# A change to a kernel

A Trainium2 kernel in raw Bass. Each change is traced through the code before it is run; then its result is given, and at the end why.

## The inputs

From the reference program:

~~~python
kernel_name = 'mk_perceiver_d2_seqx_r4_ae4c87'
~~~

The reference program's inputs, by name, type and shape:

~~~text
x: float32 [32, 64, 256]
ctx_1024: float32 [32, 256, 256]
mask_1x1xSxS2_ik1: int32 [1, 1, 64, 256]
L0_xattn_ln1_g: float32 [256]
L0_xattn_ln1_b: float32 [256]
L0_xattn_ln2_g: float32 [256]
L0_xattn_ln2_b: float32 [256]
L0_xattn_Wq: float32 [256, 1024]
L0_xattn_Wkv: float32 [256, 2048]
L0_xattn_Wo: float32 [1024, 256]
L0_attn_Wq: float32 [256, 256]
L0_attn_bq: float32 [256]
L0_attn_Wk: float32 [256, 256]
L0_attn_bk: float32 [256]
L0_attn_Wv: float32 [256, 256]
L0_attn_bv: float32 [256]
L0_attn_gamma: float32 [256]
L0_attn_beta: float32 [256]
L0_ffn_w_gate: int32 [768, 256]
L0_ffn_w_up: int32 [768, 256]
L0_ffn_w_down: int32 [256, 768]
L1_xattn_Wq: float32 [256, 256]
L1_xattn_bq: float32 [256]
L1_xattn_Wk: float32 [256, 256]
L1_xattn_bk: float32 [256]
L1_xattn_Wv: float32 [256, 256]
L1_xattn_bv: float32 [256]
L1_xattn_Wo: float32 [256, 256]
L1_xattn_bo: float32 [256]
L1_attn_ln_w: float32 [256]
L1_attn_ln_b: float32 [256]
L1_attn_Wi: float32 [64, 256]
L1_attn_bi: float32 [64]
L1_attn_Wf: float32 [64, 256]
L1_attn_bf: float32 [64]
L1_attn_Wz: float32 [64, 256]
L1_attn_bz: float32 [64]
L1_attn_Wo: float32 [64, 256]
L1_attn_bo: float32 [64]
L1_attn_Wp: float32 [256, 64]
L1_attn_bp: float32 [256]
L1_ffn_Wr: float32 [256, 8]
L1_ffn_br: float32 [8]
L1_ffn_W1: float32 [8, 256, 1024]
L1_ffn_b1: float32 [8, 1024]
L1_ffn_W2: float32 [8, 1024, 256]
L1_ffn_b2: float32 [8, 256]
~~~

## The kernel

This version passes the check below. Parts that the changes do not touch are left out, as marked.

~~~python
from contextlib import ExitStack
import concourse.bass as bass
from concourse import mybir
F32 = mybir.dt.float32
F32R = mybir.dt.float32r
I32 = mybir.dt.int32
ALU = mybir.AluOpType
ACT = mybir.ActivationFunctionType
AX = mybir.AxisListType
P = 128
D = 256
KD = D // P
B = 32
S = 64
S2 = 256
T = B * S
NT = T // P
CH = 512
NCH = T // CH
EPS = 1e-5
PASSES = ((0, 0), (0, 1), (1, 0))
def rows(w):
    return w.rearrange("(k p) n -> p k n", p=P)
def column(v):
    return v.rearrange("(k p) -> p k", p=P)
def everywhere(v):
    return v.partition_broadcast(P)
class Tools:
    def __init__(self, nc, ctx, stage):
        self.nc, self.ctx, self.stage = nc, ctx, stage
    def sb(self, name, shape, dt=F32):
        return self.ctx.enter_context(self.nc.sbuf_tensor(f"{self.stage}_{name}", shape, dt))
class Sem:
    def __init__(self, sem):
        self.sem, self.n = sem, 0
    def give(self, ins):
        ins.then_inc(self.sem, 1)
        self.n += 1
        return self.n
# ... lines 40 to 50 left out
class TileStats:
    PER = 4
    def __init__(self, tools, stats, rstd_ready, tag, double=False, minus=False):
        self.raw = tools.sb("ts_raw" + tag, [P, NT, 6])
        self.tmp = tools.sb("ts_tmp" + tag, [P, 5, NT])
        self.mean = tools.sb("ts_mean" + tag, [P, NT])
        self.vareps = tools.sb("ts_var" + tag, [P, NT])
        self.rstd = tools.sb("ts_rstd" + tag, [P, NT])
        self.half = tools.sb("ts_half" + tag, [P, NT])
        self.stats, self.rstd_ready = stats, rstd_ready
        self.steps = self.PER + 7
        self.half_sum = -0.5 if minus else 0.5
        self.gain, self.bias = (1.0 + EPS, EPS * EPS) if double else (1.0, EPS)
        self.first = 0
    def goes_on(self, stats, rstd_ready, first):
        self.stats, self.rstd_ready, self.first = stats, rstd_ready, first
    def row(self, dve, src, t):
        dve.bn_stats(self.raw[:, t, :], src).then_inc(self.stats, 1)
    def close(self, dve, c):
        at = slice(c * self.PER, (c + 1) * self.PER)
        base = (c - self.first) * self.steps + self.PER
        raw, tmp = self.raw[:, at, :], self.tmp[:, :, at]
        dve.wait_ge(self.stats, base)
        dve.tensor_tensor(tmp[:, 0, :], raw[:, :, 1], raw[:, :, 4], ALU.add).then_inc(self.stats, 1)
        dve.tensor_tensor(tmp[:, 1, :], raw[:, :, 1], raw[:, :, 4], ALU.subtract).then_inc(self.stats, 1)
        dve.tensor_tensor(tmp[:, 2, :], raw[:, :, 2], raw[:, :, 5], ALU.add).then_inc(self.stats, 1)
        dve.wait_ge(self.stats, base + 3)
        dve.tensor_scalar(self.mean[:, at], tmp[:, 0, :], self.half_sum, None, ALU.mult).then_inc(self.stats, 1)
        dve.tensor_tensor(tmp[:, 3, :], tmp[:, 1, :], tmp[:, 1, :], ALU.mult).then_inc(self.stats, 1)
        dve.tensor_scalar(tmp[:, 4, :], tmp[:, 2, :], self.gain / D, self.bias, ALU.mult, ALU.add).then_inc(self.stats, 1)
        dve.wait_ge(self.stats, base + 6)
        dve.scalar_tensor_tensor(out=self.vareps[:, at], in0=tmp[:, 3, :], scalar=0.25 * self.gain, in1=tmp[:, 4, :],
                                 op0=ALU.mult, op1=ALU.add).then_inc(self.stats, 1)
    def setup(self, pool, made):
        pool.memset(self.half[:, :], -0.5).then_inc(made, 1)
    def power(self, pool, c):
        at = slice(c * self.PER, (c + 1) * self.PER)
        pool.wait_ge(self.stats, (c - self.first + 1) * self.steps)
        pool.tensor_tensor(self.rstd[:, at], self.vareps[:, at], self.half[:, at], ALU.pow).then_inc(self.rstd_ready, 1)
    def apply(self, dve, out, src, t):
        return dve.tensor_scalar(out, src, self.mean[:, t:t + 1], self.rstd[:, t:t + 1], ALU.subtract, ALU.mult)
class Ahead:
    HID = 768
    CHUNKS = 3
    def __init__(self, nc, ctx):
        tools = Tools(nc, ctx, "ahead")
        self.wq, self.wkv = tools.sb("wq", [P, KD, D]), tools.sb("wkv", [P, KD, 2 * D])
        self.bq = tools.sb("bq", [P, KD])
        self.room = tools.sb("room", [P, 3 * KD * self.HID])
        self.norm = TileStats(tools, None, None, "ahead", minus=True)
        self.shift = tools.sb("shift", [P, NT])
# ... lines 102 to 104 left out
        return self.room[:, 2 * KD * self.HID:].rearrange("p (h n) -> p h n", n=D)
    def power_and_shift(self, pool, ready, c):
        norm, at = self.norm, slice(c * NT // NCH, (c + 1) * NT // NCH)
# ... lines 108 to 113 stand in the diff
    PER = NT // NCH
    with ExitStack() as ctx:
        tools = Tools(nc, ctx, "body")
        sem = lambda name: k.stage_sem("body_" + name)
        norm_l, shift_l, wq, wkv, bq = k.ahead.norm, k.ahead.shift, k.ahead.wq, k.ahead.wkv, k.ahead.bq
        norm_l.goes_on(sem("l_stats"), sem("l_rstd"), Ahead.CHUNKS)
        norm_y = TileStats(tools, sem("y_stats"), sem("y_rstd"), "y")
        norm_f = TileStats(tools, sem("f_stats"), sem("f_rstd"), "f", minus=True)
# ... lines 122 to 130 left out
        mask = tools.sb("mask", [P, P])
# ... lines 132 to 134 left out
        wf, wdf = k.ahead.weights_up(), k.ahead.weights_down()
        wgu, wd = tools.sb("wgu", [P, 2, KD, 2, HID], F32R), tools.sb("wd", [P, 2, NH, D], F32R)
        fn = tools.sb("fn", [P, PER, D])
# ... lines 138 to 144 stand in the diff
        state_psum, state_ready = sem("state_psum"), sem("state_ready")
        ctx_psum, den_step, ctx_step, y_ready = sem("ctx_psum"), sem("den_step"), sem("ctx_step"), sem("y_ready")
# ... lines 147 to 150 left out
        h_hi, h_lo, down_psum, x_done = sem("h_hi"), sem("h_lo"), sem("down_psum"), sem("x_done")
        gate_bank, up_bank, down_bank, kv_bank, st_bank, ctx_bank = (banks[0], banks[1], banks[2:4], banks[4], banks[5:7],
                                                                     banks[7])
        block = ctx.enter_context(nc.Block())
        @block.sync
        def _(sp):
            sp.dma_start(bkv[:, 0:D], everywhere(w["L0_attn_bk"])).then_inc(loads, 16)
# ... lines 158 to 172 stand in the diff
                pool.wait_ge(norm_f.rstd_ready, c + 1)
                pool.tensor_tensor(shift_f[:, at], norm_f.mean[:, at], norm_f.rstd[:, at], ALU.mult).then_inc(f_shift, 1)
            def add_beta(c):
                pool.wait_ge(l_xn, PER * (c + 1))
                at = slice(c * PER, (c + 1) * PER)
                pool.tensor_tensor(x_sb[:, at, :], x_sb[:, at, :], beta[:, :].unsqueeze(1).to_broadcast([P, PER, D]),
                                   ALU.add).then_inc(x_beta, 1)
            def hidden_low(c, h):
                n = c * NH + h
                pool.wait_ge(h_hi, n + 1)
                pool.tensor_tensor(ht[:, 1, h, :], hf[:, n % 2, :], ht[:, 0, h, :].bitcast(F32),
                                  ALU.subtract).then_inc(h_lo, 1)
            pool.wait_ge(loads, 64)
            add_beta(0)
            norm_y.power(pool, 0)
            shift_of_ffn(0)
            for c in range(1, NCH):
                add_beta(c)
                for h in range(PER):
# ... lines 192 to 203 stand in the diff
                pe.wait_ge(l_xn, PER * (c + 1))
                if c >= 1:
# ... lines 206 to 319 left out
        def _(act):
            def rows_apply(c):
                if c == Ahead.CHUNKS:
                    act.wait_ge(l_shift, 1)
                for i in range(PER):
                    t = PER * c + i
                    act.activation(xn[:, c % 2, i, :], x_sb[:, t, :], ACT.Identity, bias=shift_l[:, t:t + 1],
                                   scale=norm_l.rstd[:, t:t + 1]).then_inc(l_xn, 1)
# ... lines 328 to 394 left out
        def _(dve):
# ... lines 396 to 415 left out
            def contexts(t):
# ... lines 417 to 423 left out
                for m in range(KD):
                    dve.tensor_tensor(ctxn[:, t % 2, m * P:(m + 1) * P].rearrange("p (h d) -> p h d", d=16),
                                      src[:, m, 0:P].rearrange("p (h d) -> p h d", d=16),
                                      rden[:, t % 2, m * 8:(m + 1) * 8].unsqueeze(2).to_broadcast([P, 8, 16]),
                                      ALU.mult).then_inc(ctx_step, 1)
# ... lines 429 to 434 left out
            def scale_rows(c):
                dve.wait_ge(norm_y.rstd_ready, c + 1)
                dve.wait_ge(x_beta, c + 1)
                for i in range(PER + 2):
                    t = PER * c + i
                    if i < PER:
                        dve.scalar_tensor_tensor(out=y[:, i, :], in0=y[:, i, :], scalar=norm_y.mean[:, t:t + 1],
                                                 in1=gamma[:, :], op0=ALU.subtract, op1=ALU.mult).then_inc(scaled, 1)
                    if 1 <= i <= PER:
                        dve.wait_ge(scaled, t)
                        dve.scalar_tensor_tensor(out=x_sb[:, t - 1, :], in0=y[:, i - 1, :], scalar=norm_y.rstd[:, t - 1:t],
                                                 in1=x_sb[:, t - 1, :], op0=ALU.mult, op1=ALU.add).then_inc(x_lin, 1)
# ... lines 447 to 450 left out
            def rows_stats(c):
                for i in range(PER):
                    norm_l.row(dve, x_sb[:, PER * c + i, :], PER * c + i)
            def ffn_low(c):
                for half in range(2):
                    dve.wait_ge(f_hi, 2 * c + half + 1)
                    cols = lambda a: ft[:, a, :, half * 2 * P:(half + 1) * 2 * P]
                    dve.tensor_tensor(cols(1), st_bank[half][:, :].rearrange("p (k n) -> p k n", k=KD),
                                      cols(0).bitcast(F32), ALU.subtract).then_inc(f_lo, 1)
            def hidden(c, h):
# ... lines 461 to 466 left out
                dve.tensor_tensor(hf[:, n % 2, :], silu[:, n % 2, :], up_bank[:, :], ALU.mult).then_inc(h_done, 1)
            def residual(c, i):
# ... lines 469 to 474 stand in the diff
            for kd in range(KD):
                dve.wait_ge(gu_hi, kd + 1)
                dve.tensor_tensor(wgu[:, 1, kd], wf[:, kd], wgu[:, 0, kd].bitcast(F32), ALU.subtract).then_inc(gu_lo, 1)
# ... lines 478 to 484 stand in the diff
                    t = PER * c + i
                    if c >= 1:
# ... lines 487 to 494 left out
                        y_row(t - 1)
                    if i == 0 and c + 1 == Ahead.CHUNKS:
# ... lines 497 to 502 stand in the diff
                    hidden(c - 1, NH - 1)
                scale_rows(c)
# ... lines 505 to 507 left out
                if c + 1 < NCH:
# ... lines 509 to 511 left out
                ffn_low(c)
                if c >= 1:
# ... lines 514 to 522 stand in the diff
    MASKED = 1e20
    N, SEG, FORGET = 64, CH // 2, -1e30
    E, F = 8, 1024
    NF = F // P
    STEPS = NCH * NF
    BISECTIONS = 25
    THRESH = 1e-9
    HALF_B = B // 2
# ... lines 531 to 537 stand in the diff
            rows_a = Tools(nc, inner, "rows").sb("a", [P, NCH, 2, KD, CH])
        xt = tools.sb("xt", [P, NCH, 2, KD, CH], F32R)
        with ExitStack() as inner:
            raw0 = Tools(nc, inner, "raw0").sb("w", [P, 2, KD * F])
        lo0 = tools.sb("lo0", [P, 2, KD * F], F32R)
        with ExitStack() as inner:
            q_bd = Tools(nc, inner, "q").sb("bd", [P, B, KD, 2, S])
        hi0 = tools.sb("hi0", [P, 2, KD * F], F32R)
        with ExitStack() as inner:
# ... lines 547 to 556 left out
        part = lambda n: room[:, n * KD * CH:(n + 1) * KD * CH]
# ... lines 558 to 560 left out
        kept = room[:, :].rearrange("p (t d) -> p t d", d=D)
        xn_a = lambda t: rows_a[:, t // 4, 0].rearrange("p k n -> p (k n)")[:, t % 4 * D:(t % 4 + 1) * D]
# ... lines 563 to 573 stand in the diff
            kt = att.sb("kt", [P, 2, KD, S2])
            vz = att.sb("vz", [P, 2, 2, KD, R, 2 * W32])
            ones = att.sb("ones", [P, 2 * W32])
            mark = att.sb("mark", [P, 4])
            sc = att.sb("sc", [P, KD, R, S2])
            low = att.sb("low", [P, KD, R])
            p = att.sb("p", [P, KD, R, S2])
# ... lines 581 to 588 stand in the diff
        acc = moe.sb("acc", [P, NT, D])
        hi1 = moe.sb("hi1", [P, 2, KD * F], F32R)
        b2 = moe.sb("b2", [P, E, D])
        xs, dif, sq = (moe.sb(n, [P, NT, E]) for n in ("xs", "dif", "sq"))
        top, tau, dm, tau_m, f_lo, f_m, inc = (moe.sb(n, [P, NT]) for n in
                                               ("top", "tau", "dm", "tau_m", "f_lo", "f_m", "inc"))
        raw, hi, lo = (raw0, raw1), (hi0, hi1), (lo0, lo1)
        def w1(par, a):
# ... lines 597 to 604 stand in the diff
        k_psum, k_done, v_psum, v_done = sem("k_psum"), sem("k_done"), sem("v_psum"), sem("v_done")
        s_psum, s_low, p_ready, pt_psum, pt_done = sem("s_psum"), sem("s_low"), sem("p_ready"), sem("pt_psum"), sem("pt_done")
# ... lines 607 to 609 left out
        r_const = sem("r_const")
# ... lines 611 to 617 left out
        y_psum, y_read, x_step, x_done, stored = sem("y_psum"), sem("y_read"), sem("x_step"), sem("x_done"), sem("stored")
# ... lines 619 to 631 left out
        side_place = {u: n for n, u in enumerate(side_order)}
        def side_of(kind, c, j):
            return banks[7] if side_place[kind, c, j] < len(in_slot) else banks[1]
# ... lines 635 to 637 left out
        block = ctx.enter_context(nc.Block())
        @block.sync
# ... lines 640 to 663 stand in the diff
                sp.dma_start(wr[:, :, :], rows(w["L1_ffn_Wr"])).then_inc(late_loads, 16)
                for g, n in enumerate("ifzo"):
# ... lines 666 to 668 left out
            for g, n in enumerate("ifzo"):
                sp.dma_start(wg[:, :, g, :], rows(w[f"L1_attn_W{n}"])).then_inc(late_loads, 16)
# ... lines 671 to 675 left out
            def load_weights(e):
# ... lines 677 to 679 left out
                if e >= 2:
                    sp.wait_ge(y_psum, NCH * (e - 1))
# ... lines 682 to 686 left out
            for i in range(2, NT):
                context(i)
# ... lines 689 to 694 left out
            for c in range(NCH):
                sp.wait_ge(x_done, 4 * c + 4)
                sp.dma_start(out.rearrange("(t p) d -> p t d", p=P)[:, 4 * c:4 * c + 4, :],
# ... lines 698 to 722 stand in the diff
                ins.then_inc(c_lo, 1)
            def output_bias(t):
                pool.wait_ge(r_xn, t + 1)
                pool.tensor_tensor(x_sb[:, t, :], x_sb[:, t, :], bp[:, :], ALU.add).then_inc(x_bp, 1)
            def low_half(g):
# ... lines 728 to 736 stand in the diff
                if b % 2 == 0 and b // 2 + 1 < NT:
                    split_keys(b // 2 + 1)
                c = b // 8 - 1
                if b % 8 == 1 and c >= 0:
                    norm_r.power(pool, c)
# ... lines 742 to 744 left out
                if b % 8 == 3 and c >= 1:
                    norm_m.power(pool, c - 1)
# ... lines 747 to 757 left out
        def _(pe):
            def turn_rows(c):
                for i in range(4):
# ... lines 761 to 764 left out
                    for kd in range(KD):
                        mm = pe.transpose(banks[4 + i][:, kd * P:(kd + 1) * P], xn_a(t)[:, kd * P:(kd + 1) * P], k.ident[:, :])
                    mm.then_inc(a_psum, 1)
            def queries(c):
                pe.wait_ge(a_xt, 4 * c + 4)
                for m in range(KD):
                    if c >= 1:
                        pe.wait_ge((q_act, q_dve)[m], c)
                    for kd in range(KD):
                        mm = pe.matmul(s_bank[m][:, :], wq[:, kd, m * P:(m + 1) * P], xt_a(c)[:, kd, :],
                                       start=kd == 0, stop=kd == KD - 1)
# ... lines 776 to 782 stand in the diff
                    pe.wait_ge(x_att, b // 2 - 1)
                for m in range(KD):
                    mm = product3(pe, proj_bank[:, m * S2:(m + 1) * S2], lambda a, kd: wk[:, a, kd, m * P:(m + 1) * P],
                                  lambda a, kd: ctx_t[:, i % 2, a, kd, half * S2:(half + 1) * S2])
                mm.then_inc(k_psum, 1)
            def values_proj(b):
                i, half = b // 2, b % 2
                pe.wait_ge(k_done, b + 1)
                for t in range(2):
                    at = half * S2 + t * P
                    mm = product3(pe, proj_bank[:, t * D:(t + 1) * D], lambda a, kd: ctx_t[:, i % 2, a, kd, at:at + P],
                                  lambda a, kd: wv[:, a, kd, :])
                mm.then_inc(v_psum, 1)
# ... lines 796 to 837 left out
            def side_step(kind, c, j):
                n = side_place[kind, c, j]
                side = side_of(kind, c, j)
# ... lines 841 to 872 left out
            def output(e, n):
# ... lines 874 to 877 left out
                if at == 0 and e == E - 1 and c >= 2:
                    pe.wait_ge(x_done, 4 * (c - 1))
                elif at == 0 and NCH * e + c >= 2:
                    pe.wait_ge(y_read, 2 * (NCH * e + c) - 2)
# ... lines 882 to 891 left out
            def router(c):
                pe.wait_ge(wr_split, 2)
                if c == 0:
                    pe.wait_ge(x_att, NT)
                for t in range(4 * c, 4 * c + 4):
# ... lines 897 to 911 stand in the diff
            pe.wait_ge(late_loads, 16 * 20)
            pe.wait_ge(a_xt, NT)
            pe.transpose(banks[7][:, 0:E * NF], b1r[:, :], k.ident[0:E * NF, 0:E * NF]).then_inc(side_psum, 1)
            pe.wait_ge(q_act, NCH)
            pe.wait_ge(q_dve, NCH)
            pe.wait_ge(b_cols, 1)
            pe.wait_ge(loads, 96)
# ... lines 919 to 952 left out
        def _(act):
# ... lines 954 to 958 left out
            def queries(c):
                act.wait_ge(q_psum, KD * c + 1)
                for par in range(2):
                    ins = act.activation(q_bd[:, 8 * c:8 * c + 8, 0, par, :],
                                         s_bank[0][:, :].rearrange("p (b q) -> p b q", q=S), ACT.Identity,
                                         bias=q_bias[:, par, 0:1], scale=q_scale[:, par:par + 1])
                ins.then_inc(q_act, 1)
            def keys_proj(b):
                act.wait_ge(k_psum, b + 1)
                for m in range(KD):
                    ins = act.activation(kt[:, b % 2, m, :], proj_bank[:, m * S2:(m + 1) * S2], ACT.Identity,
                                         bias=bk[:, m:m + 1])
                ins.then_inc(k_done, 1)
# ... lines 972 to 981 left out
            def side_read(kind, c, j):
                side = side_of(kind, c, j)
                if kind == "rt":
                    act.wait_ge(side_psum, side_place[kind, c, j] + 2)
                    for kd in range(KD):
                        ins = act.activation(xt_r[:, kd, j * SEG:(j + 1) * SEG], side[:, kd * SEG:(kd + 1) * SEG], ACT.Identity,
                                             bias=lnb[:, kd:kd + 1], scale=lnw[:, kd:kd + 1])
                    ins.then_inc(r_xt, 1)
                if kind == "rg" and j == 1:
                    act.wait_ge(side_psum, side_place[kind, c, j] + 2)
                    act.activation(z[:, :], side[:, 0:SEG], ACT.Tanh, bias=gate_bias[:, 2:3]).then_inc(r_zo, 1)
                    act.activation(o[:, :], side[:, SEG:2 * SEG], ACT.Tanh, bias=o_bias[:, :], scale=0.5).then_inc(r_zo, 1)
                if kind == "mt":
                    act.wait_ge(side_psum, side_place[kind, c, j] + 2)
                    act.copy(xt[:, c, 0, :, j * SEG:(j + 1) * SEG],
                             side[:, :].rearrange("p (k n) -> p k n", k=KD)).then_inc(m_hi, 1)
# ... lines 998 to 1004 left out
            def expert0_high(which):
# ... lines 1006 to 1008 left out
                act.copy(hi0[:, which], raw0[:, which]).then_inc(e_hi, 1)
            def relu(e, n):
# ... lines 1011 to 1014 left out
                bias = b1[:, e * NF + n % NF:e * NF + n % NF + 1]
                act.activation(h[:, n % 2, 0, :], h_bank[n % 2][:, :], ACT.Relu, bias=bias).then_inc(h_hi, 1)
                act.activation(hr[:, n % 2, :], h_bank[n % 2][:, :], ACT.Relu, bias=bias).then_inc(h_f, 1)
            def keep_output(e, c):
                act.wait_ge(y_psum, NCH * e + c + 1)
                for m in range(KD):
# ... lines 1021 to 1034 stand in the diff
            queries(2)
            queries(3)
# ... lines 1037 to 1043 stand in the diff
                    turn(b - 1, 1)
                for r in range(1, R):
                    weights_of(b, 0, r)
                if b + 1 < B:
                    keys_proj(b + 1)
# ... lines 1049 to 1060 left out
            for n in range(E * STEPS):
# ... lines 1062 to 1071 left out
                if n % NF == 1 and NF < n <= 2 * STEPS + 1:
                    keep_output((n // NF - 1) // NCH, (n // NF - 1) % NCH)
        @block.vector
# ... lines 1075 to 1081 stand in the diff
            def rows_stats(c):
                for t in range(4 * c, 4 * c + 4):
# ... lines 1084 to 1090 stand in the diff
                dve.wait_ge(q_psum, KD * c + 2)
                for par in range(2):
                    ins = dve.tensor_scalar(q_bd[:, 8 * c:8 * c + 8, 1, par, :],
                                            s_bank[1][:, :].rearrange("p (b q) -> p b q", q=S), q_scale[:, par:par + 1],
                                            q_bias[:, par, 1:2], ALU.mult, ALU.add)
                ins.then_inc(q_dve, 1)
            def values_proj(b):
                dve.wait_ge(v_psum, b + 1)
                if b >= 2:
                    dve.wait_ge(o_psum, b - 1)
                to = vz[:, b % 2].rearrange("p t m r e -> p (t m r e)").rearrange("p (u e) -> p u e", e=2 * W32)
                src = proj_bank[:, :].rearrange("p (u h e) -> p u h e", h=2, e=HD)
                bias = bv[:, :, :].rearrange("p t (u h e) -> p (t u) h e", h=2, e=HD)
                for par in range(2):
                    at = par * (W32 + HD)
                    ins = dve.tensor_tensor(to[:, :, at:at + HD], src[:, :, par, :], bias[:, :, par, :], ALU.add)
                ins.then_inc(v_done, 1)
# ... lines 1108 to 1116 left out
            def normalise(b):
# ... lines 1118 to 1123 left out
                dve.tensor_tensor(ot[:, i % 2, :, half * S:(half + 1) * S], o_bank[:, 0:KD * S].rearrange("p (m q) -> p m q", q=S),
                                  rden[:, :].rearrange("p (m q) -> p m q", q=S), ALU.mult).then_inc(o_read, 1)
            def add_bias(i):
                dve.tensor_tensor(x_sb[:, i, :], x_sb[:, i, :], bo[:, :], ALU.add).then_inc(x_bo, 1)
            def residual(i):
                dve.wait_ge(w_psum, i + 1)
                dve.wait_ge(x_bo, i + 1)
                dve.tensor_tensor(x_sb[:, i, :], x_sb[:, i, :], proj_bank[:, 0:D], ALU.add).then_inc(x_att, 1)
# ... lines 1132 to 1173 left out
            def side_read(kind, c, j):
                side = side_of(kind, c, j)
# ... lines 1176 to 1205 left out
            def split_weights(e):
# ... lines 1207 to 1210 left out
                for which in range(2):
                    dve.wait_ge(s.sem, s.n - 1 + which)
                    dve.tensor_tensor(lo[par][:, which], raw[par][:, which], hi[par][:, which].bitcast(F32),
                                      ALU.subtract).then_inc(e_lo, 1)
            def split_piece(e, n):
# ... lines 1216 to 1222 left out
                ins = dve.tensor_tensor(lo[par][:, which, at], raw[par][:, which, at], hi[par][:, which, at].bitcast(F32),
# ... lines 1224 to 1242 left out
            def slot_late(b):
# ... lines 1244 to 1247 left out
                if b % 8 == 1 and b >= 9:
                    norm_r.close(dve, b // 8 - 1)
                if b % 8 == 2 and b >= 10:
                    cell_apply(b // 8 - 1)
                if b % 8 == 4 and b >= 20:
# ... lines 1253 to 1288 stand in the diff
            dve.tensor_scalar(wp[:, :], wp[:, :], 0.5, None, ALU.mult).then_inc(r_const, 1)
            dve.tensor_scalar(o_bias[:, :], gate_bias[:, 3:4], 0.5, None, ALU.mult).then_inc(r_const, 1)
            dve.wait_ge(wr_split, 1)
            dve.tensor_tensor(wrs[:, 1], wr[:, :, :], wrs[:, 0].bitcast(F32), ALU.subtract).then_inc(wr_split, 1)
# ... lines 1293 to 1313 left out
            def entmax():
                dve.wait_ge(router_psum, NCH)
# ... lines 1316 to 1411 left out
class RowStats:
    def __init__(self, tools, n, stats, rstd_ready, tag, double=False):
        self.n = n
        self.raw = tools.sb("rs_raw" + tag, [P, n, 6])
        self.tmp = tools.sb("rs_tmp" + tag, [P, 5, n])
        self.mean = tools.sb("rs_mean" + tag, [P, n])
        self.vareps = tools.sb("rs_var" + tag, [P, n])
        self.rstd = tools.sb("rs_rstd" + tag, [P, n])
        self.half = tools.sb("rs_half" + tag, [P, n])
        self.stats, self.rstd_ready = stats, rstd_ready
        self.steps = n + 7
        self.gain, self.bias = (1.0 + EPS, EPS * EPS) if double else (1.0, EPS)
    def row(self, dve, src, t):
        dve.bn_stats(self.raw[:, t, :], src).then_inc(self.stats, 1)
# ... lines 1426 to 1440 left out
    def power(self, pool, base):
        pool.wait_ge(self.stats, base + self.steps)
        pool.tensor_tensor(self.rstd[:, :], self.vareps[:, :], self.half[:, :], ALU.pow).then_inc(self.rstd_ready, 1)
    def apply(self, dve, out, src, t):
        return dve.tensor_scalar(out, src, self.mean[:, t:t + 1], self.rstd[:, t:t + 1], ALU.subtract, ALU.mult)
def latent_attention(nc, k, x_sb, banks, w):
    INNER = 1024
    HD = 64
    NU = INNER // P
# ... lines 1450 to 1452 left out
    with ExitStack() as ctx:
        tools = Tools(nc, ctx, "lat")
        sem = lambda name: k.stage_sem("lat_" + name)
        norm_a = RowStats(tools, 2, sem("a_stats"), sem("a_rstd"), "a", double=True)
# ... lines 1457 to 1460 left out
        wq, wk, wv = (tools.sb(n, [P, 2, KD, INNER], F32R) for n in ("wq", "wk", "wv"))
        wo = tools.sb("wo", [P, 2, NU, D], F32R)
        ctx_raw = tools.sb("ctx_raw", [P, 4, D])
# ... lines 1464 to 1483 left out
        w_hi = [sem(n + "_hi") for n in ("wq", "wk", "wv", "wo")]
        w_lo = [sem(n + "_lo") for n in ("wq", "wk", "wv", "wo")]
        ctx_in, ctx_ready, xl_ready, lat_in = sem("ctx_in"), sem("ctx_ready"), sem("xl_ready"), [sem("lat_in0"), sem("lat_in1")]
# ... lines 1487 to 1493 left out
        o_psum, o_hi, o_lo, w_psum, x_done = sem("o_psum"), sem("o_hi"), sem("o_lo"), sem("w_psum"), sem("x_done")
# ... lines 1495 to 1551 left out
        def _(sp):
            rows_x = w["x"].rearrange("(t p) d -> p t d", p=P)
            pairs = w["ctx_1024"].rearrange("(t p) d -> p t d", p=P)
            def load_weight(n):
                dst, name, col = weights[n]
                stage = raw[n]
# ... lines 1558 to 1659 left out
        def _(pe):
            def latents_turned(c, off, _a):
                i = 2 * c + off
                dst = free_bank(pe, "m", c, off, 0)
# ... lines 1664 to 1672 left out
            def context_turned(c, off, kd):
                i = 2 * c + off
                dst = free_bank(pe, "t", c, off, kd)
# ... lines 1676 to 1680 left out
            def queries(c, off, a):
                i = 2 * c + off
                dst = free_bank(pe, "q", c, off, a)
# ... lines 1684 to 1690 left out
            def keys(c, off, a):
                i = 2 * c + off
                hp, half = a // 2, a % 2
                dst = free_bank(pe, "k", c, off, a)
# ... lines 1695 to 1699 left out
            def values(c, off, a):
                vp, b = a // 2, a % 2
                dst = free_bank(pe, "v", c, off, a)
# ... lines 1703 to 1708 left out
            def latent_values(c, off, a):
                i = 2 * c + off
                dst = free_bank(pe, "l", c, off, a)
# ... lines 1712 to 1715 left out
            def project_output(c, off, _a):
                i = 2 * c + off
                dst = free_bank(pe, "w", c, off, 0)
# ... lines 1719 to 1797 left out
        def _(act):
            def latents_turned(c, off, _a):
# ... lines 1800 to 1803 left out
                for kd in range(KD):
                    ins = act.activation(lt_f[:, off % 2, kd, :], src[:, kd * P:(kd + 1) * P], ACT.Identity,
                                         bias=b_l[:, kd:kd + 1], scale=g_l[:, kd:kd + 1])
                ins.then_inc(m_f, 1)
            def context_turned(c, off, kd):
# ... lines 1809 to 1811 left out
                act.activation(kv_f[:, kd, :], bank_of("t", c, off, kd)[:, :], ACT.Identity,
                               bias=b_kv[:, kd:kd + 1], scale=g_kv[:, kd:kd + 1]).then_inc(t_f, 1)
# ... lines 1814 to 1829 left out
            def weights_of(c, off, hp, h):
                u = 2 * hp + h
                act.wait_ge(s_max, 16 * (2 * c + off) + u + 1)
                act.activation(p[:, hp % 2, h * LK:(h + 1) * LK], s_bank[h][:, 0:LK], ACT.Exp,
                               bias=neg_max[:, u:u + 1], accum_out=rsum[:, u:u + 1]).then_inc(p_exp, 1)
# ... lines 1835 to 1862 left out
            def split_weight(n):
                act.wait_ge(w_in[n], 16)
                dst = weights[n][0]
# ... lines 1866 to 1884 left out
        def _(dve):
            def split_weight(n):
                dve.wait_ge(w_hi[n], 1)
                dst = weights[n][0]
# ... lines 1889 to 1908 left out
            def context_split(c, off, kd):
# ... lines 1910 to 1917 left out
                for b, cols in ((0, slice(0, 2)), (1, slice(3, 5))):
                    ins = dve.tensor_tensor(both(1)[:, cols, :], src[:, 2 * b:2 * b + 2, :], both(0)[:, cols, :].bitcast(F32),
# ... lines 1920 to 1947 left out
            def slot(c, off, s, first, last):
# ... lines 1949 to 1980 left out
                if s == 4 and 1 <= i <= 4 * Ahead.CHUNKS:
                    dve.wait_ge(x_done, i)
# ... lines 1983 to 2003 left out
            dve.wait_ge(norm_a.rstd_ready, 1)
            for t in range(2):
                norm_a.apply(dve, xl[:, t, :], x_sb[:, t, :], t).then_inc(xl_ready, 1)
# ... lines 2007 to 2017 left out
                couple(c, first=c == 0, last=c == COUPLES - 1)
            output(COUPLES - 1, 1, NU - 2)
# ... lines 2020 to 2026 stand in the diff
    def sem(self, name):
        return self.ctx.enter_context(self.nc.semaphore(name))
    def stage_sem(self, name):
        self.of_stage.append(self.nc.alloc_semaphore(name=name))
        return self.of_stage[-1]
    def end_stage(self):
# ... lines 2033 to 2039 stand in the diff
        k = Shared(nc, ctx)
        x_sb = ctx.enter_context(nc.sbuf_tensor("x_sb", [P, NT, D], F32))
        k.ident = ctx.enter_context(nc.sbuf_tensor("ident", [P, P], F32))
        k.head_mask = ctx.enter_context(nc.sbuf_tensor("head_mask", [P, 8], F32))
        banks = [ctx.enter_context(nc.psum_tensor(f"bank{i}", [P, 512], F32)) for i in range(8)]
# ... lines 2045 to 2053 stand in the diff
           "L1_attn_Wi", "L1_attn_Wf", "L1_attn_Wz", "L1_attn_Wo", "L1_attn_Wp"]
def kernel(**inputs):
    import numpy as _np
# ... lines 2057 to 2077 left out
~~~

## The check

Each version is built for the chip and then run in the instruction-level simulator with its race detector on. The run must end, and the outputs must be finite and agree with the reference within bounds. A version can fail by a data race, a semaphore race, a deadlock, NaN or inf, wrong values, a read of memory that it has not written, or a refusal by the build. The simulator fills memory that was never written with NaN and refuses most reads of bytes that still belong to an earlier tile.

## Change 1, to the kernel above

~~~diff
--- before.py
+++ after.py
@@ -108,6 +108,21 @@
         norm.power(pool, c)
         pool.wait_ge(norm.rstd_ready, c - norm.first + 1)
         pool.tensor_tensor(self.shift[:, at], norm.mean[:, at], norm.rstd[:, at], ALU.mult).then_inc(ready, 1)
+class Near:
+    CHUNKS = 3
+    def __init__(self, nc, ctx):
+        tools = RightSide(nc, ctx)
+        sb = tools.sb
+        self.ctx_raw = sb("ctx_raw", [P, 2, KD, 2 * S2])
+        self.ctx_t = sb("ctx_t", [P, 2, 2, KD, 2 * S2], F32R)
+        self.wq, self.wk, self.wv = sb("wq", [P, KD, D]), sb("wk", [P, 2, KD, D], F32R), sb("wv", [P, 2, KD, D], F32R)
+        self.bq, self.bk = sb("bq", [P, KD]), sb("bk", [P, KD])
+        self.norm = TileStats(tools, None, None, "near")
+class RightSide:
+    def __init__(self, nc, ctx):
+        self.nc, self.ctx = nc, ctx
+    def sb(self, name, shape, dt=F32):
+        return self.ctx.enter_context(self.nc.sbuf_tensor(f"right_{name}", shape, dt, side="right"))
 def linear_feed(nc, k, x_sb, banks, w):
     HID = Ahead.HID
     NH = HID // P
@@ -138,7 +153,11 @@
         ft = tools.sb("ft", [P, 2, KD, CH], F32R)
         silu, hf = tools.sb("silu", [P, 2, CH]), tools.sb("hf", [P, 2, CH])
         ht = tools.sb("ht", [P, 2, NH, CH], F32R)
+        kv_raw = tools.sb("kv_raw", [P, 2, KD, D])
+        near = k.near
+        near.norm.goes_on(sem("near_stats"), sem("near_rstd"), 0)
         loads, consts = sem("loads"), sem("consts")
+        near_in, near_hi, near_lo = sem("near_in"), sem("near_hi"), sem("near_lo")
         l_shift, f_shift, l_xn, l_psum, l_xt = sem("l_shift"), sem("f_shift"), sem("l_xn"), sem("l_psum"), sem("l_xt")
         q_psum, q_done, kv_psum = sem("q_psum"), sem("q_done"), sem("kv_psum")
         k_pre, k_ready, v_ready = sem("k_pre"), sem("k_ready"), sem("v_ready")
@@ -158,15 +177,24 @@
             sp.dma_start(bkv[:, D:2 * D], everywhere(w["L0_attn_bv"])).then_inc(loads, 16)
             sp.dma_start(gamma[:, :], everywhere(w["L0_attn_gamma"])).then_inc(loads, 16)
             sp.dma_start(beta[:, :], everywhere(w["L0_attn_beta"])).then_inc(loads, 16)
+            with nc.allow_non_contiguous_dma(reason="biases as columns"):
+                sp.dma_start(near.bq[:, :], column(w["L1_xattn_bq"])).then_inc(near_in, 16)
+                sp.dma_start(near.bk[:, :], column(w["L1_xattn_bk"])).then_inc(near_in, 16)
+            sp.dma_start(near.wq[:, :, :], rows(w["L1_xattn_Wq"])).then_inc(near_in, 16)
+            for g, n in enumerate(("k", "v")):
+                sp.dma_start(kv_raw[:, g], rows(w["L1_xattn_W" + n])).then_inc(near_in, 16)
+            for i in range(2):
+                sp.dma_start(near.ctx_raw[:, i], rows(w["ctx_turned"])[:, :, i * 2 * S2:(i + 1) * 2 * S2]).then_inc(near_in, 16)
             sp.wait_ge(loads, 64)
+            sp.wait_ge(near_in, 112)
         @block.gpsimd
         def _(pool):
-            for norm in (norm_y, norm_f):
+            for norm in (norm_y, norm_f, near.norm):
                 norm.setup(pool, consts)
             pool.memset(vext[:, :, :, P:P + 1], 1.0).then_inc(consts, 1)
             pool.tensor_copy(mask[:, :].rearrange("p (h d) -> p h d", d=16),
                              k.head_mask[:, :].unsqueeze(2).to_broadcast([P, 8, 16])).then_inc(consts, 1)
-            pool.wait_ge(consts, 4)
+            pool.wait_ge(consts, 5)
             def shift_of_ffn(c):
                 at = slice(c * PER, (c + 1) * PER)
                 norm_f.power(pool, c)
@@ -192,12 +220,16 @@
                     hidden_low(c - 1, h)
                     if h == 1 and c + 1 == Ahead.CHUNKS:
                         k.ahead.power_and_shift(pool, l_shift, c + 1)
+                if c >= 2:
+                    near.norm.power(pool, c - 2)
                 norm_y.power(pool, c)
                 hidden_low(c - 1, PER)
                 hidden_low(c - 1, PER + 1)
                 shift_of_ffn(c)
             for h in range(NH):
                 hidden_low(NCH - 1, h)
+                if h == 3:
+                    near.norm.power(pool, NCH - 2)
         @block.tensor
         def _(pe):
             def turn_rows(c):
@@ -469,6 +501,25 @@
                 n = PER * c + i
                 dve.wait_ge(down_psum, n + 1)
                 dve.tensor_tensor(x_sb[:, n, :], x_sb[:, n, :], down_bank[n % 2][:, 0:D], ALU.add).then_inc(x_done, 1)
+            def near_rows(c):
+                dve.wait_ge(x_done, PER * (c + 1))
+                for i in range(PER):
+                    near.norm.row(dve, x_sb[:, PER * c + i, :], PER * c + i)
+            def near_split(h):
+                if h == 0:
+                    dve.wait_ge(near_in, 112)
+                    for g, dst in enumerate((near.wk, near.wv)):
+                        dve.tensor_copy(dst[:, 0], kv_raw[:, g]).then_inc(near_hi, 1)
+                if h == 1:
+                    dve.wait_ge(near_hi, 2)
+                    for g, dst in enumerate((near.wk, near.wv)):
+                        dve.tensor_tensor(dst[:, 1], kv_raw[:, g], dst[:, 0].bitcast(F32), ALU.subtract).then_inc(near_lo, 1)
+                if h == 4:
+                    dve.tensor_copy(near.ctx_t[:, 0, 0], near.ctx_raw[:, 0]).then_inc(near_hi, 1)
+                if h == 5:
+                    dve.wait_ge(near_hi, 3)
+                    dve.tensor_tensor(near.ctx_t[:, 0, 1], near.ctx_raw[:, 0], near.ctx_t[:, 0, 0].bitcast(F32),
+                                      ALU.subtract).then_inc(near_lo, 1)
             for kd in range(KD):
                 dve.tensor_copy(wgu[:, 0, kd], wf[:, kd]).then_inc(gu_hi, 1)
             dve.tensor_copy(wd[:, 0], wdf).then_inc(wd_hi, 1)
@@ -478,7 +529,7 @@
             dve.wait_ge(wd_hi, 1)
             dve.tensor_tensor(wd[:, 1], wdf, wd[:, 0].bitcast(F32), ALU.subtract).then_inc(wd_lo, 1)
             dve.wait_ge(loads, 64)
-            dve.wait_ge(consts, 4)
+            dve.wait_ge(consts, 5)
             keys_values(0)
             for c in range(NCH):
                 for i in range(PER + 1):
@@ -497,6 +548,10 @@
                         rows_stats(c + 1)
                     if i == 1 and c + 1 == Ahead.CHUNKS:
                         norm_l.close(dve, c + 1)
+                    if i == 2 and c >= 2:
+                        near_rows(c - 2)
+                    if i == 3 and c >= 2:
+                        near.norm.close(dve, c - 2)
                     if i == PER:
                         norm_y.close(dve, c)
                 if c >= 1:
@@ -514,9 +569,15 @@
                     residual(c - 1, 3)
             for h in range(NH):
                 hidden(NCH - 1, h)
+                near_split(h)
+                if h == 2:
+                    near_rows(NCH - 2)
+                if h == 3:
+                    near.norm.close(dve, NCH - 2)
             for i in range(PER):
                 residual(NCH - 1, i)
             dve.wait_ge(x_done, NT)
+            dve.wait_ge(near_lo, 3)
 def decoder(nc, k, x_sb, banks, w, out):
     HD, R = 16, 4
     W32 = 2 * HD
@@ -531,7 +592,8 @@
     with ExitStack() as ctx:
         tools = Tools(nc, ctx, "dec")
         sem = lambda name: k.stage_sem("dec_" + name)
-        norm_a = TileStats(tools, sem("a_stats"), sem("a_rstd"), "a")
+        norm_a = k.near.norm
+        norm_a.goes_on(sem("a_stats"), sem("a_rstd"), Near.CHUNKS)
         norm_r = TileStats(tools, sem("r_stats"), sem("r_rstd"), "r", double=True)
         norm_m = TileStats(tools, sem("m_stats"), sem("m_rstd"), "m")
         with ExitStack() as inner:
@@ -563,11 +625,9 @@
         xt_a = lambda c: rows_a[:, c, 1]
         with ExitStack() as inner:
             att = Tools(nc, inner, "att")
-            ctx_raw = att.sb("ctx_raw", [P, 2, KD, 2 * S2])
-            ctx_t = att.sb("ctx_t", [P, 2, 2, KD, 2 * S2], F32R)
-            wq, wo = att.sb("wq", [P, KD, D]), att.sb("wo", [P, KD, D])
-            wk, wv = (att.sb(n, [P, 2, KD, D], F32R) for n in ("wk", "wv"))
-            bq, bk = att.sb("bq", [P, KD]), att.sb("bk", [P, KD])
+            ctx_raw, ctx_t, wq, wk, wv = k.near.ctx_raw, k.near.ctx_t, k.near.wq, k.near.wk, k.near.wv
+            bq, bk = k.near.bq, k.near.bk
+            wo = att.sb("wo", [P, KD, D])
             own, q_scale, q_bias = att.sb("own", [P, 2]), att.sb("q_scale", [P, 2]), att.sb("q_bias", [P, 2, KD])
             bv, bo = att.sb("bv", [P, 2, D]), att.sb("bo", [P, D])
             mask = att.sb("mask", [P, S2])
@@ -581,8 +641,8 @@
             pt = att.sb("pt", [P, KD, R, 2, P])
             rden = att.sb("rden", [P, KD * S])
             ot = att.sb("ot", [P, 2, KD, P])
-            wkr, wvr = (sc[:, m].rearrange("p r n -> p (r n)")[:, 0:KD * D].rearrange("p (k n) -> p k n", k=KD) for m in range(2))
             mask_i = p[:, 0, 0, :].bitcast(I32)
+            k.near_room.close()
         moe = Tools(nc, ctx, "moe")
         h = moe.sb("h", [P, 2, 2, CH], F32R)
         hr = moe.sb("hr", [P, 2, CH])
@@ -597,8 +657,7 @@
             return (lo if a else hi)[par][:, 0].rearrange("p (k n) -> p k n", k=KD)
         def w2(par, a):
             return (lo if a else hi)[par][:, 1].rearrange("p (f n) -> p f n", f=NF)
-        q_loads, kv_loads, loads = sem("q_loads"), sem("kv_loads"), sem("loads")
-        consts, pre, w_hi = sem("consts"), sem("pre"), sem("w_hi")
+        loads, consts, pre = sem("loads"), sem("consts"), sem("pre")
         a_xn, a_psum, a_xt = sem("a_xn"), sem("a_psum"), sem("a_xt")
         q_psum, q_act, q_dve = sem("q_psum"), sem("q_act"), sem("q_dve")
         ctx_in, c_hi, c_lo = [sem("ctx_in0"), sem("ctx_in1")], sem("c_hi"), sem("c_lo")
@@ -640,24 +699,15 @@
         def _(sp):
             keys = rows(w["ctx_turned"])
             def context(i):
-                if i >= 2:
-                    sp.wait_ge(c_lo, i - 1)
+                if i >= 3:
+                    sp.wait_ge(c_lo, i - 2)
                 sp.dma_start(ctx_raw[:, i % 2], keys[:, :, i * 2 * S2:(i + 1) * 2 * S2]).then_inc(ctx_in[i % 2], 16)
-            sp.dma_start(wq[:, :, :], rows(w["L1_xattn_Wq"])).then_inc(q_loads, 16)
-            with nc.allow_non_contiguous_dma(reason="a bias as a column"):
-                sp.dma_start(bq[:, :], column(w["L1_xattn_bq"])).then_inc(q_loads, 16)
-            sp.dma_start(wkr, rows(w["L1_xattn_Wk"])).then_inc(kv_loads, 16)
-            context(0)
-            sp.dma_start(wvr, rows(w["L1_xattn_Wv"])).then_inc(kv_loads, 16)
-            with nc.allow_non_contiguous_dma(reason="a bias as a column"):
-                sp.dma_start(bk[:, :], column(w["L1_xattn_bk"])).then_inc(kv_loads, 16)
             sp.dma_start(wo[:, :, :], rows(w["L1_xattn_Wo"])).then_inc(loads, 16)
             for half in range(2):
                 sp.dma_start(mask_i[half * S:(half + 1) * S, :], w["mask_1x1xSxS2_ik1"]).then_inc(loads, 16)
             for t in range(2):
                 sp.dma_start(bv[:, t, :], everywhere(w["L1_xattn_bv"])).then_inc(loads, 16)
             sp.dma_start(bo[:, :], everywhere(w["L1_xattn_bo"])).then_inc(loads, 16)
-            context(1)
             with nc.allow_non_contiguous_dma(reason="vectors as columns"):
                 sp.dma_start(lnw[:, :], column(w["L1_attn_ln_w"])).then_inc(late_loads, 16)
                 sp.dma_start(lnb[:, :], column(w["L1_attn_ln_b"])).then_inc(late_loads, 16)
@@ -698,25 +748,23 @@
                              x_sb[:, 4 * c:4 * c + 4, :]).then_inc(stored, 16)
             sp.wait_ge(stored, 16 * NCH)
             for half in range(2):
-                sp.wait_ge(ctx_in[half], 16 * NT // 2)
+                sp.wait_ge(ctx_in[half], 16 * (NT // 2 - 1))
                 sp.wait_ge(w_in[half], 32 * (E // 2))
             sp.wait_ge(b2_in, 16)
-            sp.wait_ge(q_loads, 32)
-            sp.wait_ge(kv_loads, 48)
             sp.wait_ge(loads, 96)
             sp.wait_ge(late_loads, 16 * 20)
         @block.gpsimd
         def _(pool):
-            for norm in (norm_a, norm_r, norm_m):
+            for norm in (norm_r, norm_m):
                 norm.setup(pool, r_const)
             pool.memset(vz[:, :, :, :, :, :], 0.0).then_inc(consts, 1)
             pool.memset(ones[:, :], 0.0).then_inc(consts, 1)
             pool.wait_ge(consts, 2)
             pool.memset(ones[:, 0:HD], 1.0).then_inc(consts, 1)
             pool.memset(ones[:, W32 + HD:2 * W32], 1.0).then_inc(consts, 1)
-            pool.wait_ge(r_const, 3)
+            pool.wait_ge(r_const, 2)
             def split_keys(i):
-                pool.wait_ge(c_hi, i + 1)
+                pool.wait_ge(c_hi, i)
                 for kd in range(KD):
                     ins = pool.tensor_tensor(ctx_t[:, i % 2, 1, kd], ctx_raw[:, i % 2, kd], ctx_t[:, i % 2, 0, kd].bitcast(F32),
                                              ALU.subtract)
@@ -728,9 +776,6 @@
                 pool.wait_ge(h_f, g + 1)
                 pool.tensor_tensor(h[:, g % 2, 1, :], hr[:, g % 2, :], h[:, g % 2, 0, :].bitcast(F32),
                                    ALU.subtract).then_inc(h_lo, 1)
-            for c in range(NCH - 1):
-                norm_a.power(pool, c)
-            split_keys(0)
             norm_a.power(pool, NCH - 1)
             pool.wait_ge(late_loads, 16 * 20)
             for b in range(B):
@@ -776,7 +821,8 @@
                     mm.then_inc(q_psum, 1)
             def keys_proj(b):
                 i, half = b // 2, b % 2
-                pe.wait_ge(c_lo, i + 1)
+                if i >= 1:
+                    pe.wait_ge(c_lo, i)
                 if b >= 1:
                     pe.wait_ge(v_done, b)
                 if b >= 4 and b % 2 == 0:
@@ -897,15 +943,13 @@
                     mm = product3(pe, router_bank[:, t * E:(t + 1) * E], lambda a, kd: xt[:, c, a, kd, t % 4 * P:(t % 4 + 1) * P],
                                   lambda a, kd: wrs[:, a, kd, :])
                 mm.then_inc(router_psum, 1)
+            keys_proj(0)
             turn_rows(0)
             turn_rows(1)
-            pe.wait_ge(q_loads, 32)
             queries(0)
-            pe.wait_ge(pre, 2)
-            keys_proj(0)
+            values_proj(0)
             turn_rows(2)
             queries(1)
-            values_proj(0)
             turn_rows(3)
             queries(2)
             queries(3)
@@ -1021,14 +1065,11 @@
                     t = 4 * c + 2 * m
                     act.copy((kept if e else acc)[:, t:t + 2, :],
                              y_bank[c % 2 * 2 + m][:, :].rearrange("p (t d) -> p t d", t=2)).then_inc(y_read, 1)
+            keys_proj(0)
             rows_turned(0)
-            act.wait_ge(kv_loads, 48)
-            act.copy(wk[:, 0], wkr).then_inc(w_hi, 1)
-            act.copy(wv[:, 0], wvr).then_inc(w_hi, 1)
             rows_turned(1)
             act.wait_ge(pre, 1)
             queries(0)
-            keys_proj(0)
             rows_turned(2)
             queries(1)
             rows_turned(3)
@@ -1037,7 +1078,7 @@
             act.wait_ge(side_psum, 1)
             act.copy(b1[:, :], banks[7][:, 0:E * NF]).then_inc(b_cols, 1)
             act.copy(wrs[:, 0], wr[:, :, :]).then_inc(wr_split, 1)
-            act.wait_ge(r_const, 5)
+            act.wait_ge(r_const, 4)
             for b in range(B):
                 weights_of(b, 0, 0)
                 if b >= 1:
@@ -1075,7 +1116,8 @@
         def _(dve):
             s = Sem(sem("vec_pre"))
             def split_keys(i):
-                dve.wait_ge(ctx_in[i % 2], 16 * (i // 2 + 1))
+                if i >= 2:
+                    dve.wait_ge(ctx_in[i % 2], 16 * (i // 2))
                 if i >= 2:
                     dve.wait_ge(v_psum, 2 * i - 2)
                 dve.tensor_copy(ctx_t[:, i % 2, 0], ctx_raw[:, i % 2]).then_inc(c_hi, 1)
@@ -1084,7 +1126,8 @@
                     norm_a.row(dve, x_sb[:, t, :], t)
                 norm_a.close(dve, c)
             def rows_apply(c):
-                dve.wait_ge(norm_a.rstd_ready, c + 1)
+                if c == Near.CHUNKS:
+                    dve.wait_ge(norm_a.rstd_ready, 1)
                 for t in range(4 * c, 4 * c + 4):
                     norm_a.apply(dve, xn_a(t), x_sb[:, t, :], t).then_inc(a_xn, 1)
             def queries(c):
@@ -1253,36 +1296,27 @@
                     moe_apply(b // 8 - 2)
                 if b in in_slot:
                     side_read(*in_slot[b])
+            rows_apply(0)
             for par in range(2):
                 s.give(dve.tensor_reduce(own[:, par:par + 1], k.head_mask[:, :].rearrange("p (r a) -> p r a", a=2)[:, :, par],
                                          AX.X, ALU.add))
-            rows_stats(0)
-            rows_stats(1)
-            rows_apply(0)
-            rows_stats(2)
-            rows_apply(1)
-            dve.wait_ge(q_loads, 32)
+            dve.wait_ge(s.sem, s.n)
             s.give(dve.tensor_scalar(q_scale[:, :], own[:, :], s_q, None, ALU.mult))
             dve.wait_ge(s.sem, s.n)
             for par in range(2):
                 s.give(dve.tensor_scalar(q_bias[:, par, :], bq[:, :], q_scale[:, par:par + 1], None, ALU.mult))
             dve.wait_ge(s.sem, s.n)
             dve.engine_nop().then_inc(pre, 1)
-            split_keys(0)
-            dve.wait_ge(w_hi, 2)
-            s.give(dve.tensor_tensor(wk[:, 1], wkr, wk[:, 0].bitcast(F32), ALU.subtract))
-            s.give(dve.tensor_tensor(wv[:, 1], wvr, wv[:, 0].bitcast(F32), ALU.subtract))
-            dve.wait_ge(s.sem, s.n)
-            dve.engine_nop().then_inc(pre, 1)
+            rows_apply(1)
+            rows_stats(3)
             queries(0)
-            rows_stats(3)
             rows_apply(2)
             dve.wait_ge(loads, 96)
-            s.give(dve.tensor_scalar(mask[:, :], mask_i, 0.0, MASKED, ALU.is_equal, ALU.mult))
+            dve.wait_ge(consts, 4)
+            values_proj(0)
             queries(1)
             rows_apply(3)
-            dve.wait_ge(consts, 4)
-            values_proj(0)
+            s.give(dve.tensor_scalar(mask[:, :], mask_i, 0.0, MASKED, ALU.is_equal, ALU.mult))
             queries(2)
             queries(3)
             dve.wait_ge(late_loads, 16 * 20)
@@ -2020,7 +2054,6 @@
             output(COUPLES - 1, 1, NU - 1)
             residual(COUPLES - 1, 1)
             dve.wait_ge(x_done, NT)
-STAGE_BODIES = {"latent_attention": latent_attention, "linear_feed": linear_feed}
 class Shared:
     def __init__(self, nc, ctx):
         self.nc, self.ctx, self.of_stage = nc, ctx, []
@@ -2033,7 +2066,6 @@
         self.nc.clear_and_free_semaphores(self.of_stage)
         self.nc.all_engine_barrier()
         self.of_stage = []
-STAGES = ["latent_attention", "linear_feed"]
 def perceiver(nc, w, scratch, out):
     ctx = ExitStack()
     with ctx:
@@ -2045,9 +2077,12 @@
         k.scratch = scratch
         with ExitStack() as inner:
             k.ahead = Ahead(nc, inner)
-            for stage in STAGES:
-                STAGE_BODIES[stage](nc, k, x_sb, banks, w)
-                k.end_stage()
+            latent_attention(nc, k, x_sb, banks, w)
+            k.end_stage()
+            k.near_room = ctx.enter_context(ExitStack())
+            k.near = Near(nc, k.near_room)
+            linear_feed(nc, k, x_sb, banks, w)
+            k.end_stage()
         decoder(nc, k, x_sb, banks, w, out)
 _TURNED = ["L0_attn_Wq", "L0_attn_Wk", "L0_attn_Wv", "L0_ffn_w_gate", "L0_ffn_w_up", "L0_ffn_w_down",
            "L1_xattn_Wq", "L1_xattn_Wk", "L1_xattn_Wv", "L1_xattn_Wo",
~~~

### Trace

1. Hunks in order.
- `Near` and `RightSide`: `ctx_raw` 8 KiB, `ctx_t` 16 KiB, `wq` 2, `wk` and `wv` 4 each, two small biases and a `TileStats`, allocated with `side="right"`.
- `linear_feed`: `kv_raw` (4 KiB) and sems `near_in/hi/lo/stats/rstd`.
- SP: seven more loads, waited at 112.
- Pool: a third `setup`, `consts` 4 to 5, `near.norm.power` for chunks 0 to 2.
- DVE: `near_rows`, `close`, `near_split`, end wait `near_lo, 3`.
- Decoder: `norm_a` continues with first=3; attention tensors alias `k.near`; `near_room.close()` before `moe`; `q_loads`, `kv_loads`, `w_hi` removed.
- SP `context` waits shift by one; pool `split_keys(0)` and three powers go; `r_const` 3 to 2 and 5 to 4.
- PE, ACT and DVE preambles are reordered.
- `STAGES` becomes explicit calls.

2. Loads in `linear_feed`. Two biases, `wq`, two `kv_raw` halves and two contexts make 7 x 16 = 112. The DVE wait 112 is the full total, so no partial count can meet it. The destinations are right-side bytes or fresh left bytes, reached after the latent stage's `end_stage` with its barrier. `kv_raw[:, g]` is [P, KD, D], matching `rows(...)`.

3. `consts`. Three setups, the `vext` memset and the mask copy give 5, and both printed waits say 5. Other users of `consts` would be in left-out lines.

4. Could `near_rows` wait for something later on DVE? At c=2, i=2 it needs `x_done` 4. `residual(0, 3)` is issued at the end of trip c=1. At c=3 it needs 8, given in trip 2. In the tail, after h=2, it needs 12, given in trip 3. Each increment precedes its wait. These x_sb rows are final in this stage, so reading them meets no writer.

5. Stats counts. `goes_on(..., 0)`: chunk 0 rows give 4 and `close` waits 4, then 7, then 10, ending at 11. Chunk 1 has base 15 and ends at 22; chunk 2 has base 26 and ends at 33. Pool waits 11, 22 and 33. All increments are DVE's.

6. A cycle between Pool and DVE? At c=2 Pool runs `near.norm.power(pool, 0)` after `hidden_low(1, 0..3)` and before `norm_y.power`. DVE closes near at i=3, before `norm_y.close` at i=4, for which Pool already had to wait at the same point. Nothing new is held up. In the tail, `power(2)` stands after `hidden_low(3, 3)`. DVE closes after `hidden(3, 3)`, which can need at most earlier low halves. No cycle.

7. `near_split`. h=0 raises `near_hi` to 2, h=1 waits 2 and raises `near_lo` to 2, h=4 makes `near_hi` 3, and h=5 waits 3 and makes `near_lo` 3. The end wait of 3 is reached. Each operand is SBUF, with an F32R output and `.bitcast(F32)` input like the `wgu` split, and `dst[:, 0]` is [P, KD, D] as is the source.

8. Do the results outlive the stage? `mean` is covered by Pool's stats wait of 33. `wk`, `wv`, `ctx_t[:, 0]` are covered by `near_lo` 3. `rstd` chunk 2 is written by Pool with an increment that nothing printed waits on. Pool then runs `hidden_low(3, 4)` and `(3, 5)`; the block end and `end_stage` barrier follow. The Trainium skill's GPSIMD page says consecutive Pool instructions are no barrier between cores; the block end, which waits for engine completion, orders this write before the decoder's read, though that code is not printed. This stays the weakest ordering, but the closing barriers stand between it and the read.

9. Decoder statistics. `goes_on(..., 3)`: `rows_stats(3)` gives 4; `close(3)` has base 0 + 4, ending at 11. Pool `power(3)` waits (3-3+1) x 11 = 11. `half` was set in the previous stage. `rows_apply(3)` waits `rstd_ready` 1, which only this power gives. Chunks 0 to 2 use finished means and rstd.

10. Context numbering. Context 0 is split already, context 1 is raw only. DVE `split_keys(1)` skips its load wait and gives `c_hi` 1; Pool at b=0 waits `c_hi` 1 and gives `c_lo` 1; PE `keys_proj(2)` waits `c_lo` 1. Middle i=8: load number 4 in slot 0, waited with 16 x 4 = 64. Last i=15: slot 1 has loads 3, 5, ..., 15, seven of them, waited with 16 x 7 = 112; final SP wait 112.
Reuse: `context(2)` overwrites context 0, consumed before the stage. `context(3)` waits `c_lo` 1, meaning context 1. `context(15)` waits 13, meaning context 13. Exact.

11. Preamble order. PE: keys0, turn0, turn1, queries0, values0, turn2, queries1. ACT: keys0 first, so `k_done` 1 comes early; then turned 0 and 1, `pre` 1, queries0. DVE: apply0, own, scale, bias, `pre`, apply1, stats3, queries0, apply2, values0, queries1. PE values0 waits `k_done` 1, satisfied. PE queries1 needs `q_act` 1 and `q_dve` 1, both earlier on their engines than anything needing turn3. DVE values0 needs `v_psum` 1, `loads` 96 and `consts` 4; the last two are independent of DVE, and `v_psum` 1 needs of DVE only apply0 and apply1, which stand earlier. No cycle.

12. Does early `keys_proj(0)` clash in PSUM? `proj_bank`'s number is left out. Formerly keys0 stood after turn1 with only `a_xt` 4 awaited, so a bank among 4 to 7 would already have overlapped turn1's reads. Values0 overwrites the same bank only after `k_done`. It sits apart from `s_bank`, since queries preceded it directly before too.

13. Removed waits. `pre` 2 guarded `wk`, `wv` lows; they are now complete earlier. `q_loads` guarded `wq`, `bq`, now covered by `near_in` 112. The new `dve.wait_ge(s.sem, s.n)` guards `own`. `mask` now comes after `values_proj(0)` and `rows_apply(3)`; it reads `mask_i` after `loads` 96. Its later consumer wait is in left-out lines; `s.n` counts it automatically if that wait uses `s`.

14. `r_const`. Two setups plus DVE's `wp` and `o_bias` make 4, which ACT awaits. Could DVE's increments meet Pool's wait of 2? DVE passes `consts` 4 first, and Pool issues its setups before those memsets, so this has the old shape with one setup fewer.

15. Space and lifetime. `near_room.close()` lets `moe` reuse right bytes. Left attention tensors now sum to about 45 KiB; `h`, `hr`, `acc`, `hi1`, `b2` sum to 8+4+16+16+8 = 52 KiB, so they now cover other attention bytes or the gap beyond. `h` and `acc` are written after expert matmuls, behind the router's `x_att, NT`; `b2`'s load wait is left out, though its offset, 44 to 52, falls near the end of or beyond the left part. Decoder total is unchanged in kind. `linear_feed` grows by about 39 KiB; printed items come to about 163 KiB of 208, and the total cannot be formed.

16. Weighing. Nothing printed fails: counts, reuse distances and engine orders all close. The riskiest access is DVE's unwaited read of `near.norm.rstd` chunk 2, closed by `self.nc.all_engine_barrier()` and the block end; after it come the unseen space total and the reuse of attention bytes by `moe`. The forecast is a pass.

Verdict before the run: it passes the check (chance of passing: 77 in 100).

### Result

The version failed with a data race.

~~~text
RaceCondition: Single-core race (core 0)
READ(att_wo) without proper synchronization with prior op WRITE(moe_h) which is Activation instruction #1622, but this READ is only synchronized with Activation instructions through #1621.
Prior Instruction I-28162 : ACT Activation wait:S[dec_h_psum]>=1 out=[dt.float32r@moe_h_set:[[2048, 128], [1, 512]]] in=[dt.float32@bank2_set:[[512, 128], [1, 512]], dt.float32@dec_b1_set:[[64, 128], [1, 1]], 1, 0] func=ActivationFunctionType.Relu  update:S[dec_h_hi]++1
Current Instruction I-21574 :  PE Matmult wait:S[dec_v_done]>=32 out=[dt.float32@bank0_set:[[512, 128], [1, 256]]] in=[dt.float32@att_wo_set:[[512, 128], [1, 256]], dt.float32@att_ot_set+256:[[512, 128], [1, 128]]] start_tensor_calc=True stop_tensor_calc=False tile_size=(128, 128) tile_position=(0, 0) 
~~~

## Trying a fix

Step 15 reached this reuse but took `h` to be safe behind the router's `x_att, NT`. The ACT relu that writes `moe_h` waits only `h_psum` 1. The PE read of `att_wo`, with `ot` at +256, is project 15, and nothing orders it before that write. Before the change the attention block began with `ctx_raw`, 8 KiB, and `h`, also 8 KiB, lay exactly on it. With `ctx_raw` and `ctx_t` gone to the right side, `wo` is first on the left, so `h` lands on `wo`, `bv`, `bo`, `mask` and `kt`. The same shift puts `hr`, `acc`, `hi1` and `b2` on later-dying bytes. One repair is to give `h` bytes already dead. A wait before the relu would depend on unprinted PE order. The freed right side restores the old pairs: `h` on `ctx_raw`, `hr` on `ctx_t`. `b2` formerly lay on `vz`, so `vz` goes first on the left.

~~~diff
--- before.py
+++ after.py
@@ -628,4 +628,5 @@
             ctx_raw, ctx_t, wq, wk, wv = k.near.ctx_raw, k.near.ctx_t, k.near.wq, k.near.wk, k.near.wv
             bq, bk = k.near.bq, k.near.bk
+            vz = att.sb("vz", [P, 2, 2, KD, R, 2 * W32])
             wo = att.sb("wo", [P, KD, D])
             own, q_scale, q_bias = att.sb("own", [P, 2]), att.sb("q_scale", [P, 2]), att.sb("q_bias", [P, 2, KD])
@@ -633,5 +634,4 @@
             mask = att.sb("mask", [P, S2])
             kt = att.sb("kt", [P, 2, KD, S2])
-            vz = att.sb("vz", [P, 2, 2, KD, R, 2 * W32])
             ones = att.sb("ones", [P, 2 * W32])
             mark = att.sb("mark", [P, 4])
@@ -645,8 +645,9 @@
             k.near_room.close()
         moe = Tools(nc, ctx, "moe")
-        h = moe.sb("h", [P, 2, 2, CH], F32R)
-        hr = moe.sb("hr", [P, 2, CH])
-        acc = moe.sb("acc", [P, NT, D])
-        hi1 = moe.sb("hi1", [P, 2, KD * F], F32R)
+        over_near = RightSide(nc, ctx)
+        h = over_near.sb("h", [P, 2, 2, CH], F32R)
+        hr = over_near.sb("hr", [P, 2, CH])
+        hi1 = over_near.sb("hi1", [P, 2, KD * F], F32R)
+        acc = over_near.sb("acc", [P, NT, D])
         b2 = moe.sb("b2", [P, E, D])
         xs, dif, sq = (moe.sb(n, [P, NT, E]) for n in ("xs", "dif", "sq"))
~~~

`h`, `hr` and `hi1` fill 28 KiB of the right side, on `ctx_raw`, `ctx_t`, `wq` and part of `wk`, whose last readers the old layout already had to respect. `acc` runs about 9 KiB past the near tensors, into the gap or onto `ot` and `pt`; its first write waits for `y_psum`, likely after project 15. The 54 KiB total stays under attention's 80 KiB. The unprinted wait of the `b2` load and the order before `acc` remain the risks, and a second hidden fault is possible. Chance of passing: 77 in 100.

The patched version passed the check.

The run confirms that the reported pair is gone; the patched version was not run on a chip. The patch cures the fault by placement and adds no wait. It gives up the reuse of left attention bytes by `h`, `hr` and `hi1`, and the change's right-side loads stay. "project 15" and the place of `acc`'s first write rest on left-out lines. The try also said that the shift put `acc` on later-dying bytes. By the printed sizes, `acc` lay on `wo` before the change, and after it on parts of `vz`, `sc` and `p`, so that does not hold for `acc`. The need for the moves of `hr`, `hi1`, `acc` and `vz` is not proven.

## Why change 1 failed

Bytes passed from one tensor to another need an order between the old tensor's last read and the new one's first write. The rule comes from the message; the Trainium skill's architecture page agrees that engines synchronise only through semaphores. Before the change, the bytes under `h` and `hr` held context data, out of use once the last keys and values are projected, so the Relu could come before the last output projection. On a chip (not run) the projection could read Relu output as weights, so harm is possible.

The trace in hindsight. Step 15 went wrong. It saw that the left `moe` tensors "now cover other attention bytes", yet never named the first pair: `wo` against `h`. It closed the matter with "behind the router's `x_att, NT`". That wait stands in `router(c)` at `c == 0`; no printed line places `router(0)` before the first hidden matmul or makes `relu` wait for `x_att`.

Step 15 also said that `near_room.close()` lets `moe` reuse right bytes. `Tools.sb` passes no `side`, so whatever room the close freed, it did not move `h` or `hr` off the left attention bytes. The patched version does that by allocating them through `RightSide`. Step 16 ranked the `near.norm.rstd` read as riskiest and put this reuse behind it.

To carry over. When a change adds, removes, resizes or reorders tensors in a scope whose bytes a later scope reuses while engines still run both phases, recompute the offsets and pair each new tenant with the old tensor beneath it. For each pair, find what orders the old tensor's last read before the first write, such as a wait, a chain of waits or a barrier.
